# A change to a kernel

A Trainium2 kernel in raw Bass. Each change is traced through the code before it is run; then its result is given, and at the end why.

## The inputs

From the reference program:

~~~python
kernel_name = 'mk_conv_preact_d2_conv_nchw256_4bc721'
~~~

The reference program's inputs, by name, type and shape:

~~~text
x: float32 [8, 256, 64, 64]
L0_conv_w_qkv: float32 [768, 256, 1, 1]
L0_conv_w_dw: float32 [768, 1, 5, 5]
L0_conv_w_pw: float32 [768, 8, 1, 1]
L0_conv_w_proj: float32 [256, 512, 1, 1]
L1_conv_weight: float32 [256, 256, 3, 3]
L1_conv_bias: float32 [256]
~~~

## The kernel

This version passes the check below. Parts that the changes do not touch are left out, as marked.

~~~python
import concourse.bass as bass
from concourse import mybir
from contextlib import ExitStack
C, S = 256, 64
NPIX = S * S
HEADS = 32
D = 8
BLK = 4
POS = BLK * BLK
NBLK = NPIX // POS
GW = S // BLK + 1
GRID = GW * GW
CHUNK = 512
NCH = NPIX // CHUNK
# ... lines 15 to 32 left out
def view(t, off, *dims):
    base = t[:]
    return bass.AP(base.tensor, base.offset + off, [list(base.ap[0])] + [list(d) for d in dims])
def dview(t, off, *dims):
    return bass.AP(t.tensor, off, [list(d) for d in dims])
def grid_offset(n):
    py, px = (2 * n) // BLK, (2 * n) % BLK
# ... lines 40 to 43 left out
    def __init__(self, sem, per, unit=1):
        self.sem, self.per, self.unit = sem, per, unit
    def credit(self, engine):
        engine.sem_inc(self.sem, self.per * self.unit)
    def at(self, b, i):
        return b * (self.per * self.unit) + (self.per + i + 1) * self.unit
# ... lines 50 to 60 left out
def group_norm_tiles(sb):
    return dict(stat=sb("stat", [128, 2, NCH, 6], f32), aggr=sb("aggr", [128, 2, 2], f32),
                small=sb("small", [128, 10, 2], f32), rs=sb("rs", [128, 2], f32),
                nb=sb("nb", [128, 2], f32), root=sb("root", [128, 2], f32))
# ... lines 65 to 69 left out
def setup(nc, K):
    with ExitStack() as st:
        def sb(name, shape, dt):
            return st.enter_context(nc.sbuf_tensor(name, shape, dt))
# ... lines 74 to 82 left out
        zeroed = st.enter_context(nc.semaphore("setup_zeroed"))
# ... lines 84 to 88 left out
        with nc.Block() as block:
# ... lines 90 to 103 left out
            def _(pool):
                for e in ebuf:
                    pool.memset(e[:], 0.0).then_inc(zeroed, 1)
            @block.vector
            def _(dve):
# ... lines 109 to 117 left out
                for t in range(6):
                    link(nc.vector.tensor_tensor(
                        view(w5, t * 25 * D, (D, 25), (1, D)), view(dw, t * 25, (1, 25), (0, D)),
                        view(pws, t * D, (0, 25), (1, D)), ALU.mult))
                    link(nc.vector.tensor_copy(w5h[:, t, :], w5[:, t, :]))
                    link(nc.vector.tensor_tensor(w5l[:, t, :], w5[:, t, :], w5h[:, t, :], ALU.subtract))
                    if t == 0:
                        dve.wait_ge(zeroed, 2)
# ... lines 126 to 135 left out
def phase_direct(nc, K):
    NB, bank = K.NB, K.bank
    with ExitStack() as st:
        def sb(name, shape, dt):
            return st.enter_context(nc.sbuf_tensor("d_" + name, shape, dt))
        signals = []
        def signal(name, per, unit=1):
            signals.append(Signal(st.enter_context(nc.semaphore("d_" + name)), per, unit))
            return signals[-1]
        wqh = sb("wqh", [128, 2, 768], f16)
        wql = sb("wql", [128, 2, 768], f16)
        X = sb("X", [128, 2, NPIX], f32)
        XH = sb("XH", [128, 2, NPIX], f16)
        XL = sb("XL", [128, 2, NPIX], f16)
        G = [sb(f"G{i}", [128, 2 * PART], f16) for i in range(3)]
        RF = sb("RF", [128, 2, NPIX], f32)
        TV = [sb(f"TV{i}", [128, 2 * 4 * 130], f16) for i in range(2)]
        XR = [sb(f"XR{i}", [128, 2, CHUNK], f32) for i in range(2)]
        A = normalised_attention_tiles(sb, 1)
        N = group_norm_tiles(sb)
        small, KS, DF, WE = N["small"], A["KS"][0], A["DF"][0], A["WE"][0]
        TK = A["qhl"][0]
        ws = view(RF, 0, (768, 2), (1, 768))
        GN_BANK, KV_BANK = 3, 7
        LINKS = 16
        wp = sb("wp", [128, 2, 256], f32)
        w_in, w_high, w_low = signal("w_in", 2, 16), signal("w_high", 1), signal("w_low", 2)
        zeroed = signal("zeroed", 5)
        x_in = [signal(f"x_in{i}", 1, 16) for i in range(NCH // 2)]
        stats_done = signal("stats_done", 1)
        mean_full, v2_ready, var_full = signal("mean_full", 1), signal("v2_ready", 1), signal("var_full", 1)
        var_ready, root_done, gn_done = signal("var_ready", 1), signal("root_done", 1), signal("gn_done", 1)
        xf_done, xl_done = signal("xf_done", 16), signal("xl_done", 16)
        xn_done = [signal(f"xn_done{i}", NCH) for i in range(2)]
# ... lines 170 to 181 left out
        qh_done, ql_done, o_full, o_done = (signal(n, 16) for n in ("qh_done", "ql_done", "o_full", "o_done"))
# ... lines 183 to 189 left out
        def cols(n):
            return slice(n * CHUNK, (n + 1) * CHUNK)
# ... lines 192 to 194 left out
        def images(e, first, body, attend):
            first(e)
            body(e, 0, False, NB > 1)
            if NB > 2:
                with e.Fori(1, NB - 1) as b:
                    body(e, b, True, True)
            if NB > 1:
                body(e, NB - 1, True, False)
            for i in range(ATTEND):
                attend(NB - 1, i)
        with nc.Block() as block:
            @block.sync
            def _(sp):
                def load_x(b, n):
                    sp.wait_ge(xl_done.sem, xl_done.at(b - 1, 4 * n + 3))
                    sp.dma_start(X[:, :, 2 * n * CHUNK:2 * (n + 1) * CHUNK],
                                 dview(K.xp, b * (C * NPIX) + 2 * n * CHUNK, (NPIX, 128), (128 * NPIX, 2), (1, 2 * CHUNK)))\
                        .then_inc(x_in[n].sem, 16)
# ... lines 213 to 225 left out
                def store_o(b, n):
                    sp.wait_ge(o_done.sem, o_done.at(b, 2 * n + 1))
# ... lines 228 to 230 left out
                def first(sp):
                    load_x(0, 0)
                    sp.dma_start(ws, K.wqkvT.rearrange("k p o -> p k o")).then_inc(w_in.sem, 16)
                    sp.dma_start(wp[:], K.wpT[0:2].rearrange("s p o -> p s o")).then_inc(w_in.sem, 16)
                    for n in range(1, NCH // 2):
                        load_x(0, n)
                def attend(b, i):
                    s = i // 2
                    if i % 2 and s >= 2:
                        store_o(b, s - 2)
                    if i % 2 and s < NCH:
                        load_xr(b, s)
                def body(sp, b, attends, more):
                    for i in range(3 * NCH):
                        if attends and i < ATTEND:
                            attend(b - 1, i)
                        if more and i % 2 == 0 and i < NCH:
                            load_x(b + 1, i // 2)
# ... lines 249 to 252 left out
                images(sp, first, body, attend)
# ... lines 254 to 258 left out
            def _(pool):
                def first(pool):
                    for s in signals:
                        if s is not chain:
                            s.credit(pool)
                    for g in G:
                        pool.memset(g[:], 0.0).then_inc(zeroed.sem, 1)
                    for t in TV:
                        pool.memset(t[:], 1.0).then_inc(zeroed.sem, 1)
                    for n in range(NCH):
                        x_high(0, n)
                def attend(b, i):
                    n = i // 2 - 1
                    if i % 2 and 0 <= n < NCH:
                        for t in range(2):
                            pool.wait_ge(qh_done.sem, qh_done.at(b, 2 * n + t))
                            pool.tensor_tensor(A["qhl"][n % 2][:, t, 1, :], A["qf"][n % 2][:, t, :],
                                               A["qhl"][n % 2][:, t, 0, :], ALU.subtract).then_inc(ql_done.sem, 1)
# ... lines 277 to 283 stand in the diff
                            attend(b - 1, i)
                    if more:
                        for n in range(NCH):
                            x_high(b + 1, n)
                images(pool, first, body, attend)
            @block.scalar
            def _(act):
                def root(b):
                    act.wait_ge(var_ready.sem, var_ready.at(b, 0))
                    act.activation(N["root"][:], small[:, 3, :], ACT.Sqrt).then_inc(root_done.sem, 1)
                def normalise(b, i):
                    n, ct = i // 2, i % 2
                    act.wait_ge(gn_done.sem, gn_done.at(b, 0))
                    act.activation(X[:, ct, cols(n)], X[:, ct, cols(n)], ACT.Identity,
                                   bias=N["nb"][:, ct:ct + 1], scale=N["rs"][:, ct:ct + 1]).then_inc(xf_done.sem, 1)
                def x_high(b, n):
                    act.wait_ge(xf_done.sem, xf_done.at(b, 2 * n))
                    act.wait_ge(p_full.sem, p_full.at(b - 1, 5 * NCH + n))
                    act.activation(XH[:, 0, cols(n)], X[:, 0, cols(n)], ACT.Copy).then_inc(xn_done[0].sem, 1)
                def split_qkv(b, T, n):
                    act.wait_ge(p_full.sem, p_full.at(b, T * NCH + n))
                    if n == 0:
                        act.wait_ge(g_stored[T % 3].sem, g_stored[T % 3].at(b, 2 * (T // 3) - 1))
                        if T < 3:
                            act.wait_ge(zeroed.sem, zeroed.at(0, 4))
                    if T >= 4:
                        act.wait_ge(qf_done.sem, qf_done.at(b, -1))
                        act.activation(RF[:, T - 4, cols(n)], ps(("p", T, n))[:], ACT.Relu).then_inc(q_relu.sem, 1)
# ... lines 312 to 340 left out
                def first(act):
# ... lines 342 to 346 left out
                def attend(b, i):
                    s = i // 2
                    if i % 2 == 0 and s < NCH:
                        repeat_reciprocals(b, s)
                    elif i % 2 and 1 <= s <= NCH:
                        scaled_q_high(b, s - 1)
# ... lines 353 to 383 left out
            def _(dve):
# ... lines 385 to 389 left out
                def stats(b, i):
                    ct, n = i % 2, i // 2
                    if i % 4 == 0:
                        dve.wait_ge(x_in[i // 4].sem, x_in[i // 4].at(b, 0))
# ... lines 394 to 396 left out
                def aggregate():
                    for c in range(2):
                        ins = nc.vector.bn_aggr(N["aggr"][:, c, :], view(N["stat"], c * NCH * 6, (1, NCH * 6)))
                    ins.then_inc(stats_done.sem, 1)
# ... lines 401 to 411 left out
                def scale_and_offset(b):
# ... lines 413 to 417 left out
                    link(nc.vector.tensor_tensor(N["rs"][:], small[:, 5, :], small[:, 8, :], ALU.mult))
                    link(nc.vector.tensor_tensor(small[:, 9, :], N["rs"][:], small[:, 0, :], ALU.mult))
                    nc.vector.tensor_scalar(N["nb"][:], small[:, 9, :], -1.0, None, ALU.mult).then_inc(gn_done.sem, 1)
                def normalise_low(b, n):
                    for ct in range(2):
                        dve.wait_ge(xn_done[ct].sem, xn_done[ct].at(b, n))
# ... lines 424 to 442 left out
                def averages(b, t):
# ... lines 444 to 449 left out
                    nc.vector.scalar_tensor_tensor(A["BD"][:], kv[:, 0:128], KS[:, t, 3:4], K.mask8[:],
                                                   ALU.mult, ALU.mult).then_inc(bd_ready.sem, 1)
# ... lines 452 to 457 left out
                def reciprocals(b, n):
                    dve.wait_ge(den_full.sem, den_full.at(b, n))
                    dve.wait_ge(rd_done.sem, rd_done.at(b, n - 2))
                    nc.vector.tensor_scalar(A["dsum"][n % 2][:], ps(("den", n))[:, 0:128], EPS_ATT * S0 * S0 / NPIX, None,
                                            ALU.add).then_inc(den_read.sem, 1)
# ... lines 463 to 472 left out
                def add_x(b, n):
                    dve.wait_ge(xr_in[n % 2].sem, xr_in[n % 2].at(b, n // 2))
                    for mt in range(2):
                        dve.wait_ge(o_full.sem, o_full.at(b, 2 * n + mt))
                        nc.vector.scalar_tensor_tensor(XR[n % 2][:, mt, :], ps(("o", n, mt))[:], 1.0 / (SQ * S0),
                                                       XR[n % 2][:, mt, :], ALU.mult, ALU.add).then_inc(o_done.sem, 1)
                def first(dve):
                    dve.wait_ge(w_in.sem, w_in.at(0, 1))
                    nc.vector.tensor_scalar(wqh[:], ws, SW, None, ALU.mult).then_inc(w_high.sem, 1)
                    dve.wait_ge(w_high.sem, w_high.at(0, 0))
                    for kt in range(2):
                        nc.vector.scalar_tensor_tensor(wql[:, kt, :], view(RF, kt * 768, (1, 768)), SW, wqh[:, kt, :],
                                                       ALU.mult, ALU.subtract).then_inc(w_low.sem, 1)
# ... lines 486 to 488 left out
                    aggregate()
# ... lines 490 to 496 left out
                def attend(b, i):
                    s = i // 2
                    if i % 2 == 0:
                        if s < NCH:
                            reciprocals(b, s)
                        if 1 <= s <= NCH:
                            scale_q(b, s - 1)
                    elif s >= 2:
                        add_x(b, s - 2)
                def body(dve, b, attends, more):
                    links[:] = b, 0
                    for i in range(3 * NCH):
                        T, n = i // NCH, i % NCH
                        split_qkv(b, T, n)
                        if attends and i < ATTEND:
# ... lines 512 to 520 stand in the diff
                    if more:
                        scale_and_offset(b + 1)
                    for g in range(NG):
# ... lines 524 to 533 left out
                    for n in range(NCH):
                        split_qkv(b, 5, n)
                        if more:
                            normalise_low(b + 1, n)
                    projection_low(b, 1)
                    assert links[1] == LINKS or not more, links
                FIRST_LINKS = 10
                images(dve, first, body, attend)
            @block.tensor
            def _(pe):
                def group_mean(b, alone=False):
                    pe.wait_ge(stats_done.sem, stats_done.at(b, 0))
                    if not alone:
                        pe.wait_ge(o_done.sem, o_done.at(b - 1, -2))
                    nc.tensor.matmul(bank[GN_BANK][:, 0:2], K.gavg[:], view(N["aggr"], 0, (2, 2)),
# ... lines 549 to 587 left out
                def sum_kv(b, t, g):
                    pe.wait_ge(tk_low.sem, tk_low.at(b, t * NG + g))
                    pe.wait_ge(tv_low.sem, tv_low.at(b, t * NG + g))
                    if g == 0:
                        pe.wait_ge(we_low.sem, we_low.at(b, t - 1))
                        pe.wait_ge(o_done.sem, o_done.at(b, -1))
# ... lines 594 to 636 left out
                def output(b, n, following):
                    pe.wait_ge(ql_done.sem, ql_done.at(b, 2 * n + 1))
                    for mt in range(2):
                        if n >= 1:
                            pe.wait_ge(o_done.sem, o_done.at(b, 2 * (n - 1) + mt))
                        elif mt == 0:
# ... lines 643 to 650 left out
                def first(pe):
# ... lines 652 to 661 left out
                def attend(b, i, following=0):
                    s = i // 2
                    if i % 2 == 0:
                        if s < NCH:
                            denominators(b, s)
                        if 1 <= s <= NCH:
                            spread(b, s - 1)
                    elif s >= 2:
                        output(b, s - 2, following)
                def body(pe, b, attends, more):
                    for i in range(3 * NCH):
# ... lines 673 to 681 stand in the diff
                        for n in range(NCH):
                            project(b, T, n)
                            if T == 4 and n == 3:
# ... lines 685 to 692 left out
                images(pe, first, body, attend)
def phase_conv(nc, K):
    NB, bank, R = K.NB, K.bank, K.R
    PAIRS = NB // 2
    KIND = {"k": 0, "v": 1, "q": 2}
    with ExitStack() as st:
        def sb(name, shape, dt):
            return st.enter_context(nc.sbuf_tensor("c_" + name, shape, dt))
        signals = []
        def signal(name, per, unit=1):
            signals.append(Signal(st.enter_context(nc.semaphore("c_" + name)), per, unit))
            return signals[-1]
        P = [{k: sb(f"P{k}{i}", [128, NB, 2 * GRID], f16) for k in KIND} for i in range(2)]
        W5 = [{k: sb(f"W5{k}{i}", [128, 2 * TW], f16) for k in KIND} for i in range(2)]
        Q16 = [sb(f"Q16{i}", [128, NB, 2, NBLK], f16) for i in range(2)]
        KV16 = {k: sb(f"{k}16", [128, PAIRS, 2, 2 * NBLK], f16) for k in "kv"}
# ... lines 709 to 714 left out
        zeroed = signal("zeroed", 2)
        c_full, c_high, c_done = (signal(n, 3 * PAIRS) for n in ("c_full", "c_high", "c_done"))
# ... lines 717 to 728 left out
        with nc.Block() as block:
            @block.sync
            def _(sp):
                def load(odd, h, kind, former=True):
                    if former:
                        sp.wait_ge(c_full.sem, c_full.at(h - 2, STEP[kind, PAIRS - 1]))
# ... lines 735 to 740 left out
                    for b in range(NB):
                        sp.dma_start(P[odd][kind][:, b, :],
                                     dview(K.grids, group * (D * POS * 2 * GRID) + b * (6 * 128 * POS * 2 * GRID),
                                           (2 * GRID, POS), (POS * 2 * GRID, D), (1, 2 * GRID))).then_inc(sig, 16)
                def store(odd, h):
                    for b in range(NB):
                        if b % 2 == 0:
                            sp.wait_ge(c_done.sem, c_done.at(h, STEP["q", b // 2]))
                        sp.dma_start(dview(K.qconv, h * (D * POS * 2 * NBLK) + b * (2 * 128 * POS * 2 * NBLK),
                                           (2 * NBLK, POS), (POS * 2 * NBLK, D), (1, 2 * NBLK)),
                                     view(Q16[odd], b * 2 * NBLK, (1, 2 * NBLK))).then_inc(q_stored[odd].sem, 16)
# ... lines 752 to 765 left out
            def _(pool):
                for s in signals:
                    s.credit(pool)
                for t in VT:
                    pool.memset(t[:], 1.0).then_inc(zeroed.sem, 1)
            @block.scalar
            def _(act):
                def body(act, hp, odd, h):
                    def high(kind, m):
                        act.wait_ge(c_full.sem, c_full.at(h, STEP[kind, m]))
# ... lines 776 to 796 left out
            def _(dve):
                dve.wait_ge(zeroed.sem, zeroed.at(0, 1))
                def body(dve, hp, odd, h):
# ... lines 800 to 813 left out
                    def head_sums(m):
# ... lines 815 to 817 left out
                        nc.vector.tensor_tensor(MS[:], view(kv, 0, (129, 2), (1, 128)),
                                                view(K.mask8, 0, (0, 2), (1, 128)), ALU.mult).then_inc(ms_done.sem, 1)
# ... lines 820 to 822 left out
                        nc.vector.tensor_reduce(view(R, h * (NB * 9) + 2 * m * 9, (9, 2), (1, 8)),
                                                view(MS, 0, (128, 2), (1, 8), (8, POS)), AX.X, ALU.add).then_inc(r_done.sem, 1)
# ... lines 825 to 839 left out
            def _(pe):
                def body(pe, hp, odd, h):
                    def conv(kind, m):
# ... lines 843 to 851 left out
                        ins.then_inc(c_full.sem, 1)
# ... lines 853 to 891 left out
def phase_out(nc, K):
    NB, bank, R = K.NB, K.bank, K.R
    PADW = S + 2
    with ExitStack() as st:
        def sb(name, shape, dt):
            return st.enter_context(nc.sbuf_tensor("o_" + name, shape, dt))
        signals = []
        def signal(name, per, unit=1):
            signals.append(Signal(st.enter_context(nc.semaphore("o_" + name)), per, unit))
            return signals[-1]
        A = normalised_attention_tiles(sb, 2)
        N = group_norm_tiles(sb)
        small, KS, DF, WE = N["small"], A["KS"], A["DF"], A["WE"]
# ... lines 905 to 907 left out
        X1 = [sb(f"X1{i}", [128, 2, NPIX], f32) for i in range(2)]
        XQ = [sb(f"XQ{i}", [128, 2, PADW * PADW], f16) for i in range(2)]
        QD = [sb(f"QD{i}", [128, 2, 4 * NBLK], f16) for i in range(2)]
        QS = [sb(f"QS{i}", [128, 2, CHUNK], f32) for i in range(2)]
# ... lines 912 to 917 stand in the diff
        w_in, w_ready = signal("w_in", 3, 16), signal("w_ready", 1)
        zeroed = signal("zeroed", 2)
        kvs_full, kvs_done = signal("kvs_full", 2), signal("kvs_done", 2)
# ... lines 921 to 924 left out
        qd_in = [signal(f"qd_in{i}", NCH // 2, 16) for i in range(2)]
        x_in = [signal(f"x_in{i}", NCH // 2, 16) for i in range(2)]
        qs_done = signal("qs_done", NCH)
        den_full, den_read, rd_done, rx_done = (signal(n, NCH) for n in ("den_full", "den_read", "rd_done", "rx_done"))
        rb_full, qf_done = signal("rb_full", 16), signal("qf_done", 16)
        qh_done, ql_done, o_full, o_done = (signal(n, 16) for n in ("qh_done", "ql_done", "o_full", "o_done"))
# ... lines 931 to 937 stand in the diff
            return {"o": n, "c": 2 + i % 2, "den": 4, "rb": 5 + n, "bd": 7, "we": 7}[kind]
        def ps(key):
            return bank[bank_of(*key)]
        def cols(n):
            return slice(n * CHUNK, (n + 1) * CHUNK)
        ATTEND = 2 * (NCH + 2)
        STEPS = 16
        def images(e, first, attend, settle, finish):
            first(e)
            for i in range(ATTEND):
                attend(0, 0, 0, i)
            settle(e)
            if NB > 2:
                with e.Fori(0, NB // 2 - 1) as it:
                    finish(e, 2 * it, 0, it, True, True)
                    finish(e, 2 * it + 1, 1, it + 1, True, True)
            finish(e, NB - 2, 0, NB // 2 - 1, True, False)
            finish(e, NB - 1, 1, 0, False, False)
# ... lines 956 to 986 stand in the diff
            def _(pool):
                def first(pool):
# ... lines 989 to 991 left out
                    for t in XQ:
                        pool.memset(t[:], 0.0).then_inc(zeroed.sem, 1)
                def attend(b, par, use, i):
                    def add(n):
                        pool.wait_ge(qd_in[n % 2].sem, qd_in[n % 2].at(b, n // 2))
                        pool.wait_ge(qf_done.sem, qf_done.at(b, 2 * (n - 2) + 1))
                        q = QD[n % 2]
                        for t in range(2):
                            ins = pool.tensor_tensor(view(QS[n % 2], t * CHUNK, (NBLK, 2), (1, NBLK)),
                                                     view(q, t * 4 * NBLK, (2 * NBLK, 2), (1, NBLK)),
                                                     view(q, t * 4 * NBLK + NBLK, (2 * NBLK, 2), (1, NBLK)), ALU.add)
                        ins.then_inc(qs_done.sem, 1)
                    def scaled_q_low(n):
                        for t in range(2):
                            pool.wait_ge(qh_done.sem, qh_done.at(b, 2 * n + t))
                            pool.tensor_tensor(A["qhl"][n % 2][:, t, 1, :], A["qf"][n % 2][:, t, :],
                                               A["qhl"][n % 2][:, t, 0, :], ALU.subtract).then_inc(ql_done.sem, 1)
                    s = i // 2
                    if i == 0:
                        add(0)
                    if i % 2 == 0 and s + 1 < NCH:
# ... lines 1013 to 1023 stand in the diff
                    act.wait_ge(bd_full.sem, bd_full.at(b, t))
                    act.activation(A["BDT"][:], ps(("bd", t))[:, 0:128], ACT.Copy).then_inc(bdt_done.sem, 1)
# ... lines 1026 to 1028 left out
                def first(act):
                    act.wait_ge(zeroed.sem, zeroed.at(0, 1))
# ... lines 1031 to 1034 left out
                def attend(b, par, use, i):
                    n = i // 2
                    if i % 2 == 0 and n < NCH:
                        act.wait_ge(rd_done.sem, rd_done.at(b, n))
                        act.wait_ge(rb_full.sem, rb_full.at(b, 2 * (n - 2) + 1))
                        act.activation(view(A["rdx"][n % 2], 0, (D, 128), (1, D)),
                                       view(A["rden"][n % 2], 0, (1, 128), (0, D)), ACT.Copy).then_inc(rx_done.sem, 1)
                    if i % 2 and 1 <= n <= NCH:
                        n -= 1
                        act.wait_ge(o_full.sem, o_full.at(b, 2 * (n - 2) + 1))
                        for t in range(2):
                            act.wait_ge(qf_done.sem, qf_done.at(b, 2 * n + t))
                            act.activation(A["qhl"][n % 2][:, t, 0, :], A["qf"][n % 2][:, t, :], ACT.Copy)\
                                .then_inc(qh_done.sem, 1)
                def second_norm(b, par, former=True):
                    act.wait_ge(var_ready.sem, var_ready.at(b, 0))
                    act.activation(N["root"][:], small[:, 3, :], ACT.Sqrt).then_inc(root_done.sem, 1)
                    act.wait_ge(gn_done.sem, gn_done.at(b, 0))
# ... lines 1053 to 1063 stand in the diff
                            attend(b + 1, 1 - par, use, i)
                            if prepares and i in (5, 11):
                                copy_bdt(b + 2, i // 11)
                            if prepares and i in (7, 13):
                                projection_high(b + 2, par, i // 13)
                        second_norm(b + 1, 1 - par)
                def settle(act):
                    second_norm(0, 0, former=False)
                images(act, first, attend, settle, finish)
            @block.vector
            def _(dve):
# ... lines 1075 to 1079 left out
                def averages(b, par, t):
                    ksum = view(KVS, t * NB * 9 + b * 9 + 8, (1, 1))
                    nc.vector.tensor_copy(KS[par][:, t, 0:1], ksum)
                    link(nc.vector.tensor_scalar(KS[par][:, t, 1:2], ksum, 1.0 / NPIX, None, ALU.mult))
# ... lines 1084 to 1086 left out
                    nc.vector.scalar_tensor_tensor(view(A["BD"], 0, (8, 16), (1, 8)),
                                                   view(KVS, t * NB * 9 + b * 9, (0, 16), (1, 8)), KS[par][:, t, 3:4],
                                                   view(K.mask8, 0, (8, 16), (1, 8)), ALU.mult, ALU.mult)\
                        .then_inc(bd_ready.sem, 1)
                    nc.vector.tensor_scalar(DF[par][:, t, :], K.headsel[:], KS[par][:, t, 1:2], None, ALU.mult)\
# ... lines 1092 to 1096 left out
                def stats(b, par, py):
                    dve.wait_ge(o_done.sem, o_done.at(b, 4 * py + 3))
                    for ct in range(2):
                        for i in range(2):
                            ins = nc.vector.bn_stats(N["stat"][:, ct, 2 * py + i, :],
                                                     view(X1[par], ct * NPIX + (py + i * S // 2) * S, (BLK * S, 8), (1, S)))
                    if py == BLK - 1:
                        link(ins)
                def aggregate():
                    for c in range(2):
                        ins = nc.vector.bn_aggr(N["aggr"][:, c, :], view(N["stat"], c * NCH * 6, (1, NCH * 6)))
                    ins.then_inc(stats_done.sem, 1)
                def group_deviation(b):
                    dve.wait_ge(mean_full.sem, mean_full.at(b, 0))
                    link(nc.vector.tensor_copy(small[:, 0, :], bank[GN_BANK][:, 0:2]))
                    link(nc.vector.tensor_tensor(small[:, 1, :], view(N["aggr"], 0, (2, 2)), small[:, 0, :], ALU.subtract))
                    link(nc.vector.tensor_tensor(small[:, 2, :], small[:, 1, :], small[:, 1, :], ALU.mult))
                    nc.vector.tensor_tensor(small[:, 4, :], small[:, 2, :], view(N["aggr"], 1, (2, 2)), ALU.add)\
                        .then_inc(v2_ready.sem, 1)
                def group_variance(b):
                    dve.wait_ge(var_full.sem, var_full.at(b, 0))
                    nc.vector.tensor_scalar(small[:, 3, :], bank[GN_BANK][:, 0:2], EPS_GN, None, ALU.add)\
                        .then_inc(var_ready.sem, 1)
                def scale_and_offset(b):
                    dve.wait_ge(root_done.sem, root_done.at(b, 0))
                    link(nc.vector.reciprocal(small[:, 5, :], N["root"][:]))
# ... lines 1123 to 1129 stand in the diff
                def first(dve):
                    dve.wait_ge(w_in.sem, w_in.at(0, 2))
                    nc.vector.tensor_scalar(w1[:], w1s, F16MAX, -F16MAX, ALU.min, ALU.max).then_inc(w_ready.sem, 1)
# ... lines 1133 to 1142 left out
                def settle(dve):
                    aggregate()
                    group_deviation(0)
                    group_variance(0)
                    scale_and_offset(0)
                    assert links[1] == PREPARE_LINKS + LINKS, links
                def attend(b, par, use, i):
                    def reciprocals(n):
                        dve.wait_ge(den_full.sem, den_full.at(b, n))
                        dve.wait_ge(rd_done.sem, rd_done.at(b, n - 2))
                        nc.vector.tensor_scalar(A["dsum"][n % 2][:], ps(("den", n))[:, 0:128], EPS_ATT * SA * SA / NPIX, None,
                                                ALU.add).then_inc(den_read.sem, 1)
# ... lines 1155 to 1157 left out
                    def scale_q(n):
                        dve.wait_ge(qs_done.sem, qs_done.at(b, n))
                        dve.wait_ge(ql_done.sem, ql_done.at(b, 2 * (n - 2) + 1))
                        for t in range(2):
                            dve.wait_ge(rb_full.sem, rb_full.at(b, 2 * n + t))
                            nc.vector.scalar_tensor_tensor(A["qf"][n % 2][:, t, :], QS[n % 2][:, t, :], KS[par][:, t, 0:1],
                                                           ps(("rb", n, t))[:], ALU.mult, ALU.mult)\
                                .then_inc(qf_done.sem, 1)
                    def add_x(n):
                        dve.wait_ge(x_in[n % 2].sem, x_in[n % 2].at(b, n // 2))
                        py, px = (2 * n) // BLK, (2 * n) % BLK
                        for mt in range(2):
                            dve.wait_ge(o_full.sem, o_full.at(b, 2 * n + mt))
                            for i in range(2):
                                ins = nc.vector.scalar_tensor_tensor(
                                    view(X1[par], mt * NPIX + py * S + px + i, (BLK * S, 16), (BLK, 16)),
                                    view(ps(("o", n, mt)), i * NBLK, (16, 16), (1, 16)), 1.0 / (SQ * SA),
                                    view(XR[n % 2], mt * CHUNK + i * NBLK, (16, 16), (1, 16)), ALU.mult, ALU.add)
                            ins.then_inc(o_done.sem, 1)
                    s = i // 2
                    if i == 0:
                        dve.wait_ge(out_stored[par].sem, out_stored[par].at(use, -1))
# ... lines 1180 to 1184 left out
                    elif s >= 2:
# ... lines 1186 to 1188 left out
                def finish(dve, b, par, use, attends, prepares):
                    links[:] = b, PREPARE_LINKS
                    for i in range(STEPS):
                        n, mt = i // 2, i % 2
                        dve.wait_ge(c_full.sem, c_full.at(b, i))
                        nc.vector.tensor_scalar(CQ[i % 2][:], ps(("c", i))[:], F16MAX, -F16MAX, ALU.min, ALU.max)\
# ... lines 1195 to 1200 stand in the diff
                        if attends and 2 * i < ATTEND:
                            attend(b + 1, 1 - par, use, 2 * i + 1)
                        if prepares and i == 1:
                            averages(b + 2, par, 0)
                        if prepares and i == 4:
                            projection_low(b + 2, par, 0)
# ... lines 1207 to 1217 stand in the diff
                images(dve, first, attend, settle, finish)
            @block.tensor
            def _(pe):
# ... lines 1221 to 1228 left out
                def group_mean(b):
                    pe.wait_ge(stats_done.sem, stats_done.at(b, 0))
                    nc.tensor.matmul(bank[GN_BANK][:, 0:2], K.gavg[:], view(N["aggr"], 0, (2, 2)),
# ... lines 1232 to 1240 left out
                def first(pe):
# ... lines 1242 to 1251 left out
                def attend(b, par, use, i):
                    def denominators(n):
                        pe.wait_ge(qs_done.sem, qs_done.at(b, n))
                        pe.wait_ge(den_read.sem, den_read.at(b, n - 1))
                        for p4 in range(4):
                            for t in range(2):
                                c = (p4 * 2 + t) * 16
                                ins = nc.tensor.matmul(ps(("den", n))[:, c:c + 16], QS[n % 2][:, t, p4 * 128:(p4 + 1) * 128],
                                                       DF[par][:, t, :], start=True, stop=True)
                        ins.then_inc(den_full.sem, 1)
                    def spread(n):
                        pe.wait_ge(rx_done.sem, rx_done.at(b, n))
                        for t in range(2):
                            pe.wait_ge(qf_done.sem, qf_done.at(b, 2 * (n - 1) + t))
                            for p4 in range(4):
                                ins = nc.tensor.transpose(ps(("rb", n, t))[:, p4 * 128:(p4 + 1) * 128],
                                                          view(A["rdx"][n % 2], (p4 * 2 + t) * 128, (1, 128)), K.id32[:])
                            ins.then_inc(rb_full.sem, 1)
                    def output(n):
                        pe.wait_ge(ql_done.sem, ql_done.at(b, 2 * n + 1))
                        for mt in range(2):
                            pe.wait_ge(o_done.sem, o_done.at(b, 2 * (n - 1) + mt))
                            for t in range(2):
                                wh, wl = (WE[par][:, t, part, mt * 128:(mt + 1) * 128] for part in range(2))
                                ins = matmul_pairs(nc, ps(("o", n, mt))[:], (wh, wl),
                                                   (A["qhl"][n % 2][:, t, 0, :], A["qhl"][n % 2][:, t, 1, :]), t == 0, t == 1)
                            ins.then_inc(o_full.sem, 1)
                    s = i // 2
                    if i == 0:
                        pe.wait_ge(df_ready.sem, df_ready.at(b, 1))
                        pe.wait_ge(we_low.sem, we_low.at(b, 1))
                    if i % 2 == 0:
                        if s < NCH:
                            denominators(s)
                        if 1 <= s <= NCH:
                            spread(s - 1)
                    elif s >= 2:
                        output(s - 2)
                def settle(pe):
                    group_mean(0)
                    group_var(0)
                def finish(pe, b, par, use, attends, prepares):
# ... lines 1294 to 1300 stand in the diff
                                ins = nc.tensor.matmul(
                                    ps(("c", i))[:], w1[:, tap * 2 + kt, mt * 128:(mt + 1) * 128],
                                    view(XQ[par], kt * PADW * PADW + (8 * n + tap // 3) * PADW + tap % 3, (PADW, 8), (1, S)),
                                    start=tap == 0 and kt == 0, stop=tap == 8 and kt == 1)
                        ins.then_inc(c_full.sem, 1)
                        if attends and 2 * i < ATTEND:
                            attend(b + 1, 1 - par, use, 2 * i)
                            attend(b + 1, 1 - par, use, 2 * i + 1)
                        if prepares and i in (2, 5):
# ... lines 1310 to 1318 stand in the diff
    pass
def build(nc, NB, xp, wqkvT, dwf, pwT, wpT, w1T, b1, ident, mask, hsel, zsel, out, scratch=None, upto=3):
    K = Space()
    K.NB, K.out = NB, out
    K.xp, K.wqkvT, K.dwf, K.pwT, K.wpT, K.w1T, K.b1 = xp, wqkvT, dwf, pwT, wpT, w1T, b1
    K.ident, K.mask, K.hsel, K.zsel = ident, mask, hsel, zsel
    shapes = dict(grids=([NB, 6, 128, POS * 2 * GRID], f16), kern5=([6 * 16, BLK, D, 2 * EROW], f16),
                  x1a=([NB, 2, 128, NPIX], f32), qconv=([NB, 2, 128, POS * 2 * NBLK], f16))
    made = scratch or {name: nc.dram_tensor(name, shape, dt).ap() for name, (shape, dt) in shapes.items()}
    K.grids, K.kern5, K.x1a, K.qconv = (made[n] for n in ("grids", "kern5", "x1a", "qconv"))
    with ExitStack() as st:
        def sb(name, shape, dt):
            return st.enter_context(nc.sbuf_tensor(name, shape, dt))
        K.id32 = sb("id32", [128, 128], f32)
        K.id16 = sb("id16", [128, 128], f16)
        K.mask8 = sb("mask8", [128, 128], f32)
        K.gavg = sb("gavg", [128, 128], f32)
        K.headsel = sb("headsel", [128, 16], f32)
        K.bias = sb("bias", [128, 2], f32)
        K.bank = [st.enter_context(nc.psum_tensor(f"bank{i}", [128, 512], f32)) for i in range(8)]
# ... lines 1339 to 1345 left out
def lay_out(x, w_qkv, w_dw, w_pw, w_proj, weight, bias):
    import numpy as np
    nb = x.shape[0]
    f = np.ascontiguousarray
    a = {}
    a["xp"] = f(x.reshape(nb, C, S // BLK, BLK, S // BLK, BLK).transpose(0, 1, 3, 5, 2, 4).reshape(nb, 2, 128, NPIX))
# ... lines 1352 to 1368 left out
def kernel(**inputs):
# ... lines 1370 to 1374 left out
    nb = arrays["xp"].shape[0]
# ... lines 1376 to 1378 left out
    build(nc, nb, out=out, **args)
    r = run_bass_kernel_spmd(nc, [arrays], core_ids=[0])
    return r.results[0]["out"]
~~~

## The check

Each version is built for the chip and then run in the instruction-level simulator with its race detector on. The run must end, and the outputs must be finite and agree with the reference within bounds. A version can fail by a data race, a semaphore race, a deadlock, NaN or inf, wrong values, a read of memory that it has not written, or a refusal by the build. The simulator fills memory that was never written with NaN and refuses most reads of bytes that still belong to an earlier tile.

## Change 1, to the kernel above

~~~diff
--- before.py
+++ after.py
@@ -277,7 +277,8 @@
                 def x_high(b, n):
                     pool.wait_ge(xf_done.sem, xf_done.at(b, 2 * n + 1))
                     pool.wait_ge(p_full.sem, p_full.at(b - 1, 5 * NCH + n))
-                    pool.tensor_copy(XH[:, 1, cols(n)], X[:, 1, cols(n)]).then_inc(xn_done[1].sem, 1)
+                    pool.tensor_tensor(XH[:, 1, cols(n)], X[:, 1, cols(n)], X[:, 1, cols(n)], ALU.max)\
+                        .then_inc(xn_done[1].sem, 1)
                 def body(pool, b, attends, more):
                     if attends:
                         for i in range(ATTEND):
@@ -512,9 +513,9 @@
                             attend(b - 1, i)
                         if more and 4 <= i < 20:
                             stats(b + 1, i - 4)
-                        if more and i == 19:
+                        if more and i == 20:
                             aggregate()
-                        if more and i == 21:
+                        if more and i == 22:
                             group_deviation(b + 1)
                         if more and i == 23:
                             group_variance(b + 1)
@@ -673,9 +674,9 @@
                         project(b, i // NCH, i % NCH)
                         if attends and i < ATTEND:
                             attend(b - 1, i, following=1)
-                        if more and i == 20:
+                        if more and i == 21:
                             group_mean(b + 1)
-                        if more and i == 22:
+                        if more and i == 23:
                             group_var(b + 1)
                     pair(b, 0)
                     for T in (3, 4):
@@ -912,6 +913,7 @@
         XR = [sb(f"XR{i}", [128, 2, CHUNK], f32) for i in range(2)]
         CQ = [sb(f"CQ{i}", [128, CHUNK], f16) for i in range(2)]
         w1s = view(X1[0], 0, (256, 18), (1, 256))
+        gate = sb("gate", [128, 1], f32)
         GN_BANK = 7
         LINKS = 16
         wp = sb("wp", [128, 2, 256], f32)
@@ -931,7 +933,7 @@
         stats_done = signal("stats_done", 1)
         mean_full, v2_ready, var_full = signal("mean_full", 1), signal("v2_ready", 1), signal("var_full", 1)
         var_ready, root_done, gn_done = signal("var_ready", 1), signal("root_done", 1), signal("gn_done", 1)
-        xq_done = signal("xq_done", NCH)
+        xq_done = [signal(f"xq_done{i}", NCH) for i in range(2)]
         c_full, cq_done, y_done = signal("c_full", 16), signal("cq_done", 16), signal("y_done", 16)
         out_stored = [signal(f"out_stored{i}", 2, 16) for i in range(2)]
         def bank_of(kind, i, n=0):
@@ -956,31 +958,45 @@
         with nc.Block() as block:
             @block.sync
             def _(sp):
+                def load_q(b, n):
+                    sp.wait_ge(qs_done.sem, qs_done.at(b, n - 2))
+                    sp.dma_start(QD[n % 2][:], dview(K.qconv, b * (2 * 128 * POS * 2 * NBLK) + n * 4 * NBLK,
+                                                     (POS * 2 * NBLK, 128), (128 * POS * 2 * NBLK, 2), (1, 4 * NBLK)))\
+                        .then_inc(qd_in[n % 2].sem, 16)
+                def load_x(b, n):
+                    sp.wait_ge(o_done.sem, o_done.at(b, 2 * (n - 2) + 1))
+                    sp.dma_start(XR[n % 2][:], dview(K.x1a, b * (C * NPIX) + n * CHUNK,
+                                                     (NPIX, 128), (128 * NPIX, 2), (1, CHUNK)))\
+                        .then_inc(x_in[n % 2].sem, 16)
                 def attend(b, par, use, i):
                     n = i // 2
-                    if i % 2 == 0 and n < NCH:
-                        sp.wait_ge(qs_done.sem, qs_done.at(b, n - 2))
-                        sp.dma_start(QD[n % 2][:], dview(K.qconv, b * (2 * 128 * POS * 2 * NBLK) + n * 4 * NBLK,
-                                                         (POS * 2 * NBLK, 128), (128 * POS * 2 * NBLK, 2), (1, 4 * NBLK)))\
-                            .then_inc(qd_in[n % 2].sem, 16)
-                        sp.wait_ge(o_done.sem, o_done.at(b, 2 * (n - 2) + 1))
-                        sp.dma_start(XR[n % 2][:], dview(K.x1a, b * (C * NPIX) + n * CHUNK,
-                                                         (NPIX, 128), (128 * NPIX, 2), (1, CHUNK)))\
-                            .then_inc(x_in[n % 2].sem, 16)
+                    if i % 2 == 0 and n + 2 < NCH:
+                        load_q(b, n + 2)
+                    elif i % 2 and n < NCH:
+                        load_x(b, n)
                 def first(sp):
                     sp.dma_start(w1s, K.w1T.rearrange("s p o -> p s o")).then_inc(w_in.sem, 16)
                     sp.dma_start(zs[:], K.zsel).then_inc(w_in.sem, 16)
                     sp.dma_start(wp[:], K.wpT[2:4].rearrange("s p o -> p s o")).then_inc(w_in.sem, 16)
+                    load_q(0, 0)
+                    load_q(0, 1)
+                def settle(sp):
+                    load_q(1, 0)
+                    load_q(1, 1)
                 def finish(sp, b, par, use, attends, prepares):
                     for i in range(STEPS):
                         if attends and 2 * i < ATTEND:
                             attend(b + 1, 1 - par, use, 2 * i)
+                            attend(b + 1, 1 - par, use, 2 * i + 1)
+                        if prepares and i == 12:
+                            load_q(b + 2, 0)
+                            load_q(b + 2, 1)
                         if i in (10, 15):
                             part, half = i // 15, NPIX // 2
                             sp.wait_ge(y_done.sem, y_done.at(b, part * 8 + 7))
                             sp.dma_start(dview(K.out, b * (C * NPIX) + part * half, (NPIX, 128), (128 * NPIX, 2), (1, half)),
                                          view(X1[par], part * half, (NPIX, 2), (1, half))).then_inc(out_stored[par].sem, 16)
-                images(sp, first, attend, lambda e: None, finish)
+                images(sp, first, attend, settle, finish)
                 for s in out_stored:
                     sp.wait_ge(s.sem, s.at(NB // 2 - 1, 1))
             @block.gpsimd
@@ -1013,11 +1029,24 @@
                         add(s + 1)
                     if i % 2 and 1 <= s <= NCH:
                         scaled_q_low(s - 1)
+                def second_norm(b, par, former=True):
+                    pool.wait_ge(gn_done.sem, gn_done.at(b, 0))
+                    if former:
+                        pool.wait_ge(c_full.sem, c_full.at(b - 2, 15))
+                    pool.tensor_tensor(gate[:], N["rs"][:, 0:1], N["nb"][:, 0:1], ALU.max)
+                    for n in range(NCH):
+                        pool.tensor_scalar(view(XQ[par], PADW * PADW + (8 * n + 1) * PADW + 1, (PADW, 8), (1, S)),
+                                           view(X1[par], NPIX + n * CHUNK, (S, 8), (1, S)),
+                                           N["rs"][:, 1:2], N["nb"][:, 1:2], ALU.mult, ALU.add).then_inc(xq_done[1].sem, 1)
+                def settle(pool):
+                    pool.wait_ge(zeroed.sem, zeroed.at(0, 1))
+                    second_norm(0, 0, former=False)
                 def finish(pool, b, par, use, attends, prepares):
                     if attends:
                         for i in range(ATTEND):
                             attend(b + 1, 1 - par, use, i)
-                images(pool, first, attend, lambda e: None, finish)
+                        second_norm(b + 1, 1 - par)
+                images(pool, first, attend, settle, finish)
             @block.scalar
             def _(act):
                 def copy_bdt(b, t):
@@ -1053,11 +1082,9 @@
                     if former:
                         act.wait_ge(c_full.sem, c_full.at(b - 2, 15))
                     for n in range(NCH):
-                        for ct in range(2):
-                            ins = act.activation(view(XQ[par], ct * PADW * PADW + (8 * n + 1) * PADW + 1, (PADW, 8), (1, S)),
-                                                 view(X1[par], ct * NPIX + n * CHUNK, (S, 8), (1, S)), ACT.Identity,
-                                                 bias=N["nb"][:, ct:ct + 1], scale=N["rs"][:, ct:ct + 1])
-                        ins.then_inc(xq_done.sem, 1)
+                        act.activation(view(XQ[par], (8 * n + 1) * PADW + 1, (PADW, 8), (1, S)),
+                                       view(X1[par], n * CHUNK, (S, 8), (1, S)), ACT.Identity,
+                                       bias=N["nb"][:, 0:1], scale=N["rs"][:, 0:1]).then_inc(xq_done[0].sem, 1)
                 def finish(act, b, par, use, attends, prepares):
                     if attends:
                         for i in range(ATTEND):
@@ -1123,7 +1150,8 @@
                     link(nc.vector.tensor_tensor(small[:, 6, :], small[:, 5, :], small[:, 5, :], ALU.mult))
                     link(nc.vector.tensor_tensor(small[:, 7, :], small[:, 6, :], small[:, 3, :], ALU.mult))
                     link(nc.vector.tensor_scalar(small[:, 8, :], small[:, 7, :], -0.5, 1.5, ALU.mult, ALU.add))
-                    dve.wait_ge(xq_done.sem, xq_done.at(b, -1))
+                    dve.wait_ge(xq_done[0].sem, xq_done[0].at(b, -1))
+                    dve.wait_ge(xq_done[1].sem, xq_done[1].at(b, -1))
                     link(nc.vector.tensor_tensor(N["rs"][:], small[:, 5, :], small[:, 8, :], ALU.mult))
                     link(nc.vector.tensor_tensor(small[:, 9, :], N["rs"][:], small[:, 0, :], ALU.mult))
                     nc.vector.tensor_scalar(N["nb"][:], small[:, 9, :], -1.0, None, ALU.mult).then_inc(gn_done.sem, 1)
@@ -1195,6 +1223,8 @@
                             .then_inc(cq_done.sem, 1)
                         if attends and 2 * i < ATTEND:
                             attend(b + 1, 1 - par, use, 2 * i)
+                        if attends and i == 10:
+                            aggregate()
                         dve.wait_ge(cq_done.sem, cq_done.at(b, i))
                         nc.vector.scalar_tensor_tensor(X1[par][:, mt, cols(n)], CQ[i % 2][:], K.bias[:, mt:mt + 1],
                                                        X1[par][:, mt, cols(n)], ALU.add, ALU.add).then_inc(y_done.sem, 1)
@@ -1207,11 +1237,9 @@
                             averages(b + 2, par, 1)
                         if prepares and i == 7:
                             projection_low(b + 2, par, 1)
-                        if attends and i == 9:
-                            aggregate()
-                        if attends and i == 10:
+                        if attends and i == 11:
                             group_deviation(b + 1)
-                        if attends and i == 11:
+                        if attends and i == 12:
                             group_variance(b + 1)
                             scale_and_offset(b + 1)
                 PREPARE_LINKS = 6
@@ -1294,7 +1322,8 @@
                     for i in range(STEPS):
                         n, mt = i // 2, i % 2
                         if mt == 0:
-                            pe.wait_ge(xq_done.sem, xq_done.at(b, min(n + 1, NCH - 1)))
+                            pe.wait_ge(xq_done[0].sem, xq_done[0].at(b, min(n + 1, NCH - 1)))
+                            pe.wait_ge(xq_done[1].sem, xq_done[1].at(b, min(n + 1, NCH - 1)))
                         pe.wait_ge(cq_done.sem, cq_done.at(b, i - 2))
                         for tap in range(9):
                             for kt in range(2):
@@ -1310,9 +1339,9 @@
                             transposed_average(b + 2, i // 5)
                         if prepares and i in (3, 6):
                             merged_projection(b + 2, i // 6)
-                        if attends and i == 10:
+                        if attends and i == 11:
                             group_mean(b + 1)
-                        if attends and i == 11:
+                        if attends and i == 12:
                             group_var(b + 1)
                 images(pe, first, attend, settle, finish)
 class Space:
~~~

### Trace

1. Hunks in order.
 - Direct phase, Pool `x_high`: copy becomes `tensor_tensor(X, X, max)` into `XH[:,1]`.
 - Direct phase, DVE: `aggregate` 19→20, `group_deviation` 21→22, variance stays at 23.
 - Direct phase, PE: `group_mean` 20→21, `group_var` 22→23, in `bank[3]`.
 - Out phase: new tile `gate` [128,1] f32; `xq_done` becomes two signals of 8.
 - SP: `load_q`/`load_x` split; QD slots 0 and 1 prefetched in `first`, `settle` and at step 12; XR loads on odd `i`.
 - Pool: `second_norm` for ct=1, writing `gate` and XQ; ACT keeps ct=0.
 - DVE: two waits before `rs`; `aggregate` at 10, deviation 11, variance 12.
 - PE: two `xq_done` waits; mean at 11, var at 12, in `bank[7]`.

2. `x_high`. Both inputs are the same f32 SBUF slice and the output is f16. max(x,x)=x, so the rounded value equals the copy's. The waits and the increment of `xn_done[1]` are the same. GpSimd touches no PSUM here. Closed.

3. Direct statistics. `stats(b+1, i-4)` runs for i=4..19, so pairs 0..15 are issued before `aggregate` at 20. PE 21: `group_mean` needs `stats_done` from DVE 20, which needs only `p_full` 20. DVE 22 waits for `mean_full` (PE 21). PE 23 projects, then waits for `v2_ready` (DVE 22). DVE 23 needs `p_full` 23 and then `var_full`; PE emits both, in that order, before `pair(b, 0)`. No cycle appears. `var_ready` already sat behind `p_full` 23, so ACT's `root` gets no dependency on a later projection.

4. Bank 3: can a projection overwrite it? `bank_of` of this phase is left out. The old occupation ran from PE 20 to the DVE read at 23; the new one runs from PE 21 to the same read. It lies inside the old interval, and the `o_done.at(b - 1, -2)` wait is kept. The links do not move either: `aggregate` has no `link`, and the others are emitted in the same order, so the total of `LINKS` stays.

5. Signals. `at(b,i) = b*per + per + i + 1`. For `xq_done[k]`, per=8: credit 8; image 0 chunk 0 gives 9; all of image 0 gives 16 = `at(1,-1)`. The Pool credit loop of this phase is in left-out lines; `signal()` appends each new one to `signals`, as with the other lists. `gate` costs 4 bytes a partition (perhaps padded), so no space sum is needed.

6. QD prefetch. `load_q(0,0)` waits for `qs_done` 7 and `load_q(0,1)` for 8; the credit is 8, so both go. Attend i=0 loads q2 after `at(0,0)`=9, meaning add(0) has finished with slot 0. i=10 loads q7 after add(5). At i=12 and 14, n+2 is 8 or more, so there is no load. Each of q0..q7 is loaded exactly once.
 Settle: `load_q(1,0)` waits `at(1,-2)`=15, which is add(6) of image 0, the last reader of slot 0; `load_q(1,1)` waits 16, add(7). Then `finish(0)` attends image 1 from q2. Its step 12 prefetches image 2. The final preparing call has b=NB-3 and loads image NB-1; `finish(NB-2)` does not prepare. With NB=2 settle covers image 1.

7. Can a `qd_in` wait be met by the wrong DMA? The Trainium skill's DMA page warns about two DMAs in flight sharing one semaphore. q(n+2) is issued only after `qs_done` for n, and Pool had waited for the full `qd_in` of n before that add. One DMA per semaphore is in flight. `x_in` is the same: `load_x(b,n)` waits `o_done` of n-2, and `add_x(n-2)` had waited for that XR.

8. Does the SP order block? The sequence is q2 x0, q3 x1, q4 x2, and so on. Middle trip: q5 (n=3) follows x2, which needs add_x(0), DVE i=5. q5 is first needed by Pool's add(5), i=8. x3 waits for add_x(1), DVE i=7, and is needed at i=11. q5's own wait is add(3), which needs `qf_done` of 1, given at DVE i=4. Last trip: x7 waits for add_x(5) at i=15 and is needed at i=19. No cycle. The step-12 prefetch needs Pool adds of b+1, which do not depend on the store at 15.

9. Pool `second_norm`, operands: f32 SBUF input, f16 SBUF output, `[128,1]` f32 scalars; no PSUM. Largest element for n=7: 4356 + 57*66 + 1 + 7*66 + 63 = 8644, below 8712. The odd element start is legal for f16 under the skill's SBUF alignment rule. `rs` and `nb` come from DVE; `gn_done` sits on the `nb` write, and `rs` is linked before it. `gate` is written and never read, and its [128,1] inputs match.

10. XQ writes. Pool settle waits `zeroed.at(0,1)`=4: credit 2 plus the two XQ memsets, so both borders are done. `finish(0)` writes XQ[1] after `c_full.at(-1,15)`=16, the credit. `finish(1)` writes XQ[0] for image 2 after `c_full.at(0,15)`=32, all of conv 0. ACT writes kt=0 only and Pool kt=1 only: disjoint. Each Q7 core stays in its own partitions, so the skill's cross-core warning on consecutive Pool instructions is not met.

11. Who orders PE and DVE against the new Pool accesses? Step i=0 waits for both signals `at(b,1)`, covering rows of chunks 0 and 1; n=7 uses min(8,7)=7. DVE rewrites `X1[par][:, mt, cols(n)]` only after `c_full(b,i)`, behind those PE waits, so Pool's read of chunk n has ended. Is overwriting `rs`/`nb` safe? `scale_and_offset(b)` waits `xq_done[0]` and `xq_done[1]` at `at(b,-1)`; the `gate` read precedes the Pool norms in the queue, and the skill gives strict FIFO for GpSimd with partitions split per core. A count of 8 from the last norm needs all cores finished. Closed.

12. Pool progress. `second_norm(b+1)` needs `gn_done(b+1)`, DVE step 12 of `finish(b)`. That needs `root_done`: ACT after its attend loop, whose inputs come from steps up to 9. Pool has already finished its attends of b+1. The adds of b+2 come afterwards, first needed in `finish(b+1)`. No cycle.

13. Out statistics. The last attend (i=19, add_x(7)) falls in step 9; `aggregate` is at 10. PE 11 `group_mean` follows `c_full` 11, whose conv waits `cq_done` 9. DVE 11 deviation, PE 12 var, DVE 12 variance: a forward chain. Bank 7 is shared with `bd`/`we`, last used at PE 6 and DVE 7. Its next use, transposed average at step 2 of the next finish, comes after DVE `averages` at step 1, which follows the variance read. Closed.

14. Weighing. No fault was found. The riskiest new access is Pool's read of `X1` ct=1 and of `rs`/`nb` against DVE's later writes. It closes by `pe.wait_ge(xq_done[1].sem, ...)` ahead of `c_full`, and by `dve.wait_ge(xq_done[1].sem, xq_done[1].at(b, -1))`. The residue is in left-out lines, such as the credit loop. The forecast is a pass.

Verdict before the run: it passes the check (chance of passing: 88 in 100).

### Result

The version was refused by the build.

~~~text
AssertionError: tensor_tensor on nc.gpsimd: max with in0 dt.float32, in1 dt.float32 and out dt.float16 has no Pool-engine datapath: with a floating-point out the Pool engine runs only pow, or add, subtract and mult on floating-point inputs (neuron-cc: NCC_IBIR766 "the Pool engine only supports pow/add/subtract/mult for float TensorTensor", or NCC_IXCG966 / NCC_IXCG083 when in0 is a 32- or 64-bit integer); use nc.vector.tensor_tensor
  line 289, in _: images(pool, first, body, attend)
  line 196, in images: first(e)
  line 269, in first: x_high(0, n)
  line 280, in x_high: pool.tensor_tensor(XH[:, 1, cols(n)], X[:, 1, cols(n)], X[:, 1, cols(n)], ALU.max)\
~~~

## Trying a fix

The build refuses `tensor_tensor` with `max` on `nc.gpsimd`: f32 inputs and f16 output. For a floating-point output the Pool engine has only pow, or add, subtract and mult on floating-point inputs. Line 280 in `x_high`, reached from line 269 of `first`, is that call; change 1 put it in place of a `tensor_copy`. Step 2 checked the value, max(x,x)=x, and not whether the engine has the operation. The out phase's Pool `second_norm` repeats the slip with f32 output: `gate` from `rs` and `nb`. The first refusal hides it. A repair has to round X to f16 unchanged. Add or mult of X with itself alters it, so the copy returns, still on Pool. Nothing printed reads `gate`, so add keeps its two reads and its place.

~~~diff
--- before.py
+++ after.py
@@ -278,6 +278,5 @@
                     pool.wait_ge(xf_done.sem, xf_done.at(b, 2 * n + 1))
                     pool.wait_ge(p_full.sem, p_full.at(b - 1, 5 * NCH + n))
-                    pool.tensor_tensor(XH[:, 1, cols(n)], X[:, 1, cols(n)], X[:, 1, cols(n)], ALU.max)\
-                        .then_inc(xn_done[1].sem, 1)
+                    pool.tensor_copy(XH[:, 1, cols(n)], X[:, 1, cols(n)]).then_inc(xn_done[1].sem, 1)
                 def body(pool, b, attends, more):
                     if attends:
@@ -1034,5 +1033,5 @@
                     if former:
                         pool.wait_ge(c_full.sem, c_full.at(b - 2, 15))
-                    pool.tensor_tensor(gate[:], N["rs"][:, 0:1], N["nb"][:, 0:1], ALU.max)
+                    pool.tensor_tensor(gate[:], N["rs"][:, 0:1], N["nb"][:, 0:1], ALU.add)
                     for n in range(NCH):
                         pool.tensor_scalar(view(XQ[par], PADW * PADW + (8 * n + 1) * PADW + 1, (PADW, 8), (1, S)),
~~~

The copy ran in the version that passed, and add is in the message's list for float inputs, so both refusals should close. No semaphore count, wait or tile size changes. The sum of `rs` and `nb` is finite, and nothing printed reads it. What remains is what the early refusal hid: the Pool `tensor_scalar` in `second_norm`, the QD prefetch and the later statistics have not yet been run. Their order traced clean, so a pass is likely. Chance of passing: 86 in 100.

The patched version passed the check.

The run confirms that the patched version builds and passes the check (the patched version was not run on a chip). The patch cures the fault for the check and adds no order. It gives up the two-input form in `x_high`, which is a `tensor_copy` again, and the `max` of `gate`, which is an add; the rest of the change stays. The `gate` add was never tested apart from it, so no run shows that its `max` alone would have been refused.

## Why change 1 failed

The rule that decides comes from the build message: on Pool, the operation of a `tensor_tensor` has to be allowed for its input and output dtypes, whatever value it would give. Before the change, `x_high` was a `tensor_copy`, and the printed Pool `tensor_tensor` calls were subtracts and adds, so no printed line asked for the refused operation.

On a chip. The build refuses this version, so no program exists and nothing reaches a chip.

The trace in hindsight. Step 2 went wrong: "max(x,x)=x, so the rounded value equals the copy's" settles the arithmetic, and "GpSimd touches no PSUM here. Closed." settles the memory. Whether Pool supports the operation with a floating-point output was never asked. Step 9 repeated this for `gate`: "its [128,1] inputs match" checks shapes and passes over the operation. Step 14's "No fault was found" falls with step 2.

A warning was in the print: in the shown lines of the passing kernel, Pool's `tensor_tensor` uses only `ALU.subtract` and `ALU.add`. `ALU.max` was thus a new engine and operation pair that needed its own check. That pattern alone does not prove the refusal; the exact rule comes from the build.

The values recounted in steps 5, 6, 9 and 10 (9 and 16; 15; 8644; 16 and 32) hold. The synchronisation reasoning was not contradicted: the patched version keeps the moved statistics, the prefetches and the split `xq_done`, and it passed.

To carry over. When a change gives a Pool `tensor_tensor` a new ALU operation, check that operation with its input and output dtypes against what Pool supports, separately from its value, shape and memory. By this message, a floating-point out allows only pow, or add, subtract and mult on floating-point inputs.
